# Reworking the hand-over from projection to attention in a graph-attention kernel: the global maximum of the destination scores, the schedule of the spread matmuls, and the exponentials of the last two tiles

A Trainium2 kernel in raw Bass, reviewed for correctness before it was run.

## The reference

~~~python
import numpy as np
import jax
import jax.numpy as jnp
def _softmax(x, axis=-1):
    return jax.nn.softmax(x, axis=axis)
def _gelu(x):
    return jax.nn.gelu(x, approximate=True)
def _silu(x):
    return jax.nn.silu(x)
def _sigmoid(x):
    return jax.nn.sigmoid(x)
def _layernorm(x, axis=-1, eps=1e-05):
    m = jnp.mean(x, axis=axis, keepdims=True)
    v = jnp.var(x, axis=axis, keepdims=True)
    return (x - m) / jnp.sqrt(v + eps)
def _scatter_add(tgt, idx, src, axis=0):
    return tgt.at[idx].add(src)
def _segment_sum(src, seg, n):
    return jax.ops.segment_sum(src, seg, n)
kernel_name = 'mk_adj_preln_d1_adj_r2_539ac5'
def setup_inputs(seed: int=0):
    np.random.seed(seed)
    _w = jnp.asarray
    def _rec_inputs():
        import jax
        import jax.numpy as jnp
        _gk = jax.random.key(seed)
        x = -0.0002928 + 1 * jax.random.normal(jax.random.fold_in(_gk, 1), (4096, 256), jnp.float32)
        _a = jax.random.bernoulli(jax.random.fold_in(_gk, 2), 0.00390625, (4096, 4096))
        adj = _a.astype(jnp.int32)
        return (x, adj)
    x, adj = _rec_inputs()
    def _L0_gnn_setup():
        import jax, jax.numpy as jnp
        import numpy as np
        N = 4096
        IN_F = 256
        OUT_F = 256
        ALPHA = 0.2
        NEG_INF = -9000000000000000.0
        key = jax.random.key(seed)
        k1, k2, k3, k4, k5 = jax.random.split(key, 5)
        x = jax.random.normal(k1, (N, IN_F), dtype=jnp.float32)
        adj = jax.random.randint(k2, (N, N), 0, 2, dtype=jnp.int32)
        W = jax.random.normal(k3, (OUT_F, IN_F), dtype=jnp.float32) / np.sqrt(IN_F)
        a1 = jax.random.normal(k4, (OUT_F,), dtype=jnp.float32) / np.sqrt(2 * OUT_F)
        a2 = jax.random.normal(k5, (OUT_F,), dtype=jnp.float32) / np.sqrt(2 * OUT_F)
        return {'x': x, 'adj': adj, 'W': W, 'a1': a1, 'a2': a2}
    _L0_gnn_all = _L0_gnn_setup()
    _L0_gnn_in = {k: v for k, v in _L0_gnn_all.items() if k in ('W', 'a1', 'a2')}
    del _L0_gnn_all
    return {'x': x, 'adj': adj, 'L0_gnn_W': _L0_gnn_in['W'], 'L0_gnn_a1': _L0_gnn_in['a1'], 'L0_gnn_a2': _L0_gnn_in['a2']}
def reference(x, adj, L0_gnn_W, L0_gnn_a1, L0_gnn_a2):
    import jax
    import jax.numpy as jnp
    def _L0_gnn_ref(x, adj, W, a1, a2):
        import jax, jax.numpy as jnp
        import numpy as np
        N = 4096
        IN_F = 256
        OUT_F = 256
        ALPHA = 0.2
        NEG_INF = -9000000000000000.0
        h = x @ W.T
        src = h @ a1
        dst = h @ a2
        e = jax.nn.leaky_relu(src[:, None] + dst[None, :], negative_slope=ALPHA)
        e = jnp.where(adj == 0, jnp.float32(NEG_INF), e)
        attention = jax.nn.softmax(e, axis=1)
        h_prime = attention @ h
        return h_prime
    h = jnp.maximum(_layernorm(x, axis=-1), 0.0)
    x = x + _L0_gnn_ref(h, adj, L0_gnn_W, L0_gnn_a1, L0_gnn_a2)
    return x
_drawn_inputs = setup_inputs
def setup_inputs(seed=0):
    import zlib
    import numpy as np
    out = dict(_drawn_inputs(seed))
    spreads = {}
    factors = {'L0_gnn_a1': 4.192}
    for name, (base, spread) in spreads.items():
        noise = np.random.default_rng([zlib.crc32(name.encode()), seed]).standard_normal(out[name].shape)
        drawn = base * np.exp(spread * noise) if base else spread * noise
        out[name] = jnp.asarray(drawn.astype(out[name].dtype))
    for name, factor in factors.items():
        out[name] = (out[name] * factor).astype(out[name].dtype)
    return out
~~~

## The kernel before

This version passed the check below.

Parts that the change does not touch are left out, as marked.

~~~python
import concourse.bass as bass
from concourse import mybir
from contextlib import ExitStack
import math
def gat_layer(nc, x, adj, adj_t, w, w_t, a1, a2, out):
    fp32, fp16, u32 = mybir.dt.float32, mybir.dt.float16, mybir.dt.uint32
    ALU, ACT, AX = mybir.AluOpType, mybir.ActivationFunctionType, mybir.AxisListType
    P = 128
    N, F = x.shape
    T = N // P
    KC = F // P
    FW = F + 2
    FD = F + 1
    EPS = 1e-5
    W_PARTS = (slice(0, F), slice(F, FW))
    RB = 8
    NG = T // RB
    WG = RB * P
    HALF = RB // 2
    U = 8
    Q = T // U
    R = 4
    AHEAD = 2
    BUSY_START, BUSY_SUMS, BUSY_SPLIT, BUSY_FIRST = 5, 1, 1, 1
    XB = 4
    CT = 512 // P
    CW = CT * P
    FIRST_PARTS = ((0, 2), (2, 4), (4, 8))
    X_CHUNKS = [(0, 2), (2, 4)] + [(a, a + XB) for a in range(XB, T, XB)]
    BATCHES = [(a, a + 2) for a in range(0, 2 * XB, 2)] + [(a, a + XB) for a in range(2 * XB, T, XB)]
    BATCH_OF = {t: m for m, (a, b) in enumerate(BATCHES) for t in range(a, b)}
    BY_VECTOR = [0, 2]
    BY_SCALAR = [1, 3] + list(range(4, T, 2))
    BY_GPSIMD = list(range(5, T, 2))
    EARLY_V = U
    RN = 8
    HN_UP = 2.0 ** 11
    W_UP = 2.0 ** 15
    P_UP = 2.0 ** 15
    H_DOWN = 2.0 ** -15
    ONE_UP = 2.0 ** 14
    DEN_LOW = 2.0 ** -6 * P_UP * ONE_UP
    DEN_TINY = 1e-30
    NEG_INF = -9e15
    SLOPE = 0.2
    GC = 4
    H_UP = HN_UP * W_UP * H_DOWN
    NORM_TINY = 1e-36
    ctx = ExitStack()
    with ctx:
        def sb(name, shape, dt=fp32):
            return ctx.enter_context(nc.sbuf_tensor(name, shape, dt))
        def sem(name):
            return ctx.enter_context(nc.semaphore(name))
        x_sb = sb("x_sb", [P, T, F])
        h_sb = sb("h_sb", [P, T, FW])
        v_sb = sb("v_sb", [P, T, 2, F + 2], fp16)
        c_row = sb("c_row", [P, N])
        adj_sb = sb("adj_sb", [P, R, WG], u32)
        p_sb = sb("p_sb", [P, R, WG])
        p_hi = sb("p_hi", [P, R, WG], fp16)
        p_lo = sb("p_lo", [P, R, WG], fp16)
        rows_sb = sb("rows_sb", [P, RB, FD])
        ident = sb("ident", [P, P])
        ones = sb("ones", [P, P])
        w_nat = sb("w_nat", [P, KC, F])
        w_f = sb("w_f", [P, KC, FW])
        w_hi = sb("w_hi", [P, KC, FW], fp16)
        w_lo = sb("w_lo", [P, KC, FW], fp16)
        a_rows = sb("a_rows", [2 * KC, P])
        a_sb = sb("a_sb", [P, 2, KC])
        squares = sb("squares", [P, KC, F])
        squares_a = sb("squares_a", [P, 2 * KC])
        sumsq = sb("sumsq", [P, 2])
        norms = sb("norms", [P, 2])
        w_scale = sb("w_scale", [P, 2])
        wa_scale = sb("wa_scale", [P, 1])
        wa_norm = sb("wa_norm", [P, 1])
        norm_tiny = sb("norm_tiny", [P, 1])
        w1_hi = sb("w1_hi", [P, KC, P], fp16)
        w1_lo = sb("w1_lo", [P, KC, P], fp16)
        exp_scale = sb("exp_scale", [P, 5])
        exp_bias = sb("exp_bias", [P, 1])
        den_scale = sb("den_scale", [P, 1])
        stats = sb("stats", [P, T, nc.vector.BN_STATS_DIM])
        moments = sb("moments", [P, T, 2])
        eps_sb = sb("eps_sb", [P, 1])
        std = sb("std", [P, T])
        rstd = sb("rstd", [P, T])
        shift = sb("shift", [P, T])
        hn_sb = sb("hn_sb", [P, RN, F])
        hnt_hi = sb("hnt_hi", [P, KC, R * P], fp16)
        hnt_lo = sb("hnt_lo", [P, KC, R * P], fp16)
        first_hi = sb("first_hi", [P, KC, WG], fp16)
        first_lo = sb("first_lo", [P, KC, WG], fp16)
        d_most = sb("d_most", [P, 1])
        d_lowest = sb("d_lowest", [P, 4])
        gp_args = sb("gp_args", [P, 2, T])
        gp = sb("gp", [P, 2, T])
        g_col = gp[:, 0, :]
        p_scale = gp[:, 1, :]
        c_blocks = sb("c_blocks", [P, T])
        table_ready = sb("table_ready", [P, 1])
        c_col = sb("c_col", [P, T])
        warm = sb("warm", [P, 1])
        den = sb("den", [P, T])
        inv_den = sb("inv_den", [P, T])
        c_turned = sb("c_turned", [T, P])
        den_least = sb("den_least", [P, 1])
        den_low = sb("den_low", [P, 1])
        den_is_low = sb("den_is_low", [P, 1])
        plain_needed = sb("plain_needed", [1, 1], mybir.dt.int32)
# ... lines 113 to 118 left out
        c_flat = nc.dram_tensor("c_flat", [T, P], fp32, kind="Internal").ap()
        ps = ctx.enter_context(nc.psum_tensor("ps", [P, 8, 512], fp32))
        bank_w, bank_n, bank_d, bank_s = 0, 1, 0, 2
        bank_h = 6
        banks_t = (4, 5, 1)
        TB = len(banks_t)
        a_turned = ps[:, bank_h + 1, 0:2 * KC]
        wa_in_psum = ps[:, bank_w, 0:2 * KC].rearrange("p (c n) -> p c n", c=KC)
        x_loaded = [sem(f"x_loaded{m}") for m in range(len(X_CHUNKS))]
        a_loaded = sem("a_loaded")
        a_all_turned = sem("a_all_turned")
# ... lines 130 to 132 left out
        pool_step = sem("pool_step")
        scales_ready = sem("scales_ready")
        w_nat_loaded = sem("w_nat_loaded")
        w_t_loaded = sem("w_t_loaded")
# ... lines 137 to 153 left out
        shift_ready = sem("shift_ready")
        hn_vector_ready = sem("hn_vector_ready")
        hn_scalar_ready = sem("hn_scalar_ready")
        hn_gpsimd_ready = sem("hn_gpsimd_ready")
        hn_turned = sem("hn_turned")
        hnt_hi_ready = sem("hnt_hi_ready")
        hnt_lo_ready = sem("hnt_lo_ready")
        h_done = sem("h_done")
        h_kept = sem("h_kept")
        d_part_ready = sem("d_part_ready")
        d_turned = sem("d_turned")
        c_bias_ready = sem("c_bias_ready")
        gp_args_ready = sem("gp_args_ready")
        d_step = sem("d_step")
        v_hi_early = sem("v_hi_early")
        last_but_one_kept = sem("last_but_one_kept")
        c_exp_ready = sem("c_exp_ready")
        c_col_ready = sem("c_col_ready")
        s_spread = sem("s_spread")
        gp_ready = sem("gp_ready")
        v_hi_ready = sem("v_hi_ready")
        v_lo_ready = sem("v_lo_ready")
        v_ones_ready = sem("v_ones_ready")
        weights_ready = sem("weights_ready")
        p_hi_ready = sem("p_hi_ready")
        p_lo_ready = sem("p_lo_ready")
        slot_free = sem("slot_free")
        rows_done = sem("rows_done")
        rows_kept = sem("rows_kept")
        den_ready = sem("den_ready")
        inv_den_ready = sem("inv_den_ready")
# ... lines 185 to 218 left out
        edges = adj_t.bitcast(u32)
        def turned(part, t):
            ring, first = (hnt_hi, first_hi) if part == "hi" else (hnt_lo, first_lo)
            return first[:, :, t * P:(t + 1) * P] if t < RB else ring[:, :, t % R * P:(t % R + 1) * P]
# ... lines 223 to 226 left out
        def _(sp):
# ... lines 228 to 245 left out
            for g in range(1, NG):
                load_c(g)
                if 1 + g < Q:
                    load_tiles(0, 1 + g, False)
            with sp.Fori(1, NG) as g:
                with sp.Fori(0, Q) as q:
                    load_tiles(g, q, False)
            for k in range(RB):
                sp.wait_ge(out_ready, (NG - 1) * RB + k + 1)
# ... lines 255 to 258 left out
            with sp.If(needed > 0):
# ... lines 260 to 264 left out
                with sp.Fori(0, T) as b:
# ... lines 266 to 269 left out
                    sp.sem_inc(blocks_finished, 1)
        @block.gpsimd
        def _(pool):
            nc.gpsimd.memset(ones[:], 1.0).then_inc(consts_ready, 1)
            nc.gpsimd.memset(eps_sb[:], EPS / HN_UP ** 2).then_inc(consts_ready, 1)
            pool.wait_ge(consts_ready, 2)
            nc.gpsimd.affine_select(out=ident[:], in_=ones[:], compare_op=ALU.is_equal, fill=0.0,
                                    base=0, pattern=[[-1, P]], channel_multiplier=1).then_inc(consts_ready, 1)
            nc.gpsimd.memset(norm_tiny[:], NORM_TINY).then_inc(norm_tiny_ready, 1)
            pool.sem_inc(rows_free, RB)
            nc.gpsimd.memset(v_sb[:, :, 0, F:FD], ONE_UP).then_inc(v_ones_ready, 1)
            for t in BY_GPSIMD:
                pool.wait_ge(shift_ready, BATCH_OF[t] + 1)
                if t >= RN:
                    pool.wait_ge(hn_turned, t - RN + 1)
                nc.gpsimd.tensor_scalar(hn_sb[:, t % RN, :], x_sb[:, t, :], moments[:, t, 0:1], rstd[:, t:t + 1],
                                        ALU.subtract, ALU.mult).then_inc(hn_gpsimd_ready, 1)
                if t == BY_GPSIMD[0]:
                    pool.wait_ge(w_hi_ready, 2)
                    nc.gpsimd.tensor_copy(w1_hi[:], w_hi[:, :, F:F + 1].to_broadcast([P, KC, P])).then_inc(w1_ready, 1)
                if t == BY_GPSIMD[1]:
                    pool.wait_ge(w_lo_ready, 2)
                    nc.gpsimd.tensor_copy(w1_lo[:], w_lo[:, :, F:F + 1].to_broadcast([P, KC, P])).then_inc(w1_ready, 1)
                if t == BY_GPSIMD[2]:
                    pool.wait_ge(norms_ready, 1)
                    nc.gpsimd.tensor_scalar(wa_norm[:], norms[:, 0:1], norms[:, 1:2], W_UP ** 2, ALU.mult, ALU.mult)\
                        .then_inc(pool_step, 1)
                    pool.wait_ge(pool_step, 1)
                    for n, factor in enumerate((-0.8, 0.8, 0.2, -0.2, -0.8 * H_DOWN)):
                        nc.gpsimd.tensor_scalar(exp_scale[:, n:n + 1], wa_norm[:], factor / H_UP, None, ALU.mult)\
                            .then_inc(scales_ready, 1)
                    pool.wait_ge(w_scale_ready, 1)
                    nc.gpsimd.tensor_scalar(den_scale[:], w_scale[:, 0:1], H_UP / ONE_UP / W_UP, None, ALU.mult)\
                        .then_inc(scales_ready, 1)
                    nc.gpsimd.tensor_scalar(den_low[:], w_scale[:, 0:1], DEN_LOW * H_UP / ONE_UP / W_UP, None, ALU.mult)\
                        .then_inc(scales_ready, 1)
            pool.wait_ge(c_blocks_ready, 1)
            for b in range(P // T):
                pool.dma_start(c_flat[:, b * T:(b + 1) * T], c_blocks[b * T:(b + 1) * T, :]).then_inc(c_flat_stored, 16)
# ... lines 309 to 317 left out
        def _(act):
# ... lines 319 to 323 left out
            def keep_h(t):
                act.wait_ge(h_done, t + 1)
                nc.scalar.activation(h_sb[:, t, :], ps[:, bank_h + t % 2, 0:FW], ACT.Copy, scale=H_DOWN)\
                    .then_inc(h_kept, 1)
            def normalise(t):
                act.wait_ge(shift_ready, BATCH_OF[t] + 1)
# ... lines 330 to 336 left out
            def split_hn_hi(t):
                act.wait_ge(hn_turned, t + 1)
                if t >= R:
                    act.wait_ge(h_done, t - R + 1)
                nc.scalar.activation(turned("hi", t), in_chunks(banks_t[t % TB]), ACT.Relu).then_inc(hnt_hi_ready, 1)
            act.wait_ge(consts_ready, 2)
# ... lines 343 to 354 left out
            act.wait_ge(w_scale_ready, 1)
            nc.scalar.activation(w_hi[:, :, 0:F], w_f[:, :, 0:F], ACT.Copy, scale=w_scale[:, 0:1]).then_inc(w_hi_ready, 1)
            std_of(1)
            act.wait_ge(wa_done, 1)
            act.wait_ge(wa_scale_ready, 1)
            nc.scalar.activation(w_hi[:, :, F:FW], wa_in_psum, ACT.Copy, scale=wa_scale[:, 0:1]).then_inc(w_hi_ready, 1)
            normalise(1)
            split_hn_hi(0)
# ... lines 363 to 432 left out
            split_hn_hi(26)
            normalise(28)
            keep_h(24)
            split_hn_hi(27)
            keep_h(25)
            normalise(30)
            split_hn_hi(28)
            keep_h(26)
            keep_h(27)
            split_hn_hi(29)
            split_hn_hi(30)
            keep_h(28)
            split_hn_hi(31)
            keep_h(29)
            nc.scalar.activation(table_ready[:], eps_sb[:], ACT.Exp)
            act.wait_ge(d_part_ready, 1)
            keep_h(T - 1)
            def values_hi(t):
                nc.scalar.activation(v_sb[:, bass.ds(t, 1), 0, 0:F], h_sb[:, bass.ds(t, 1), 0:F], ACT.Copy)\
                    .then_inc(v_hi_ready, 1)
            def exp_c(m):
                k0, k1 = FIRST_PARTS[m]
                bank, column = bank_s + k0 // CT, k0 % CT * P
                act.wait_ge(s_spread, k0 // CT + 1)
                nc.scalar.activation(c_row[:, k0 * P:k1 * P], ps[:, bank, column:column + (k1 - k0) * P], ACT.Exp,
                                     bias=exp_bias[:, 0:1], scale=exp_scale[:, 4:5]).then_inc(c_exp_ready, 1)
            def first_hi_part(m):
                k0, k1 = FIRST_PARTS[m]
                last = m == len(FIRST_PARTS) - 1
                if last:
                    act.wait_ge(weights_ready, 1)
                else:
                    act.wait_ge(part_weights_ready, m + 1)
                nc.scalar.activation(p_hi[:, 0, k0 * P:k1 * P], p_sb[:, 0, k0 * P:k1 * P], ACT.Copy, scale=p_scale[:, 0:1])\
                    .then_inc(p_hi_ready if last else part_hi_ready, 1)
            act.wait_ge(c_bias_ready, 1)
            exp_c(0)
            act.wait_ge(gp_args_ready, 1)
            nc.scalar.activation(gp[:], gp_args[:], ACT.Exp).then_inc(gp_ready, 1)
            exp_c(1)
            exp_c(2)
            act.wait_ge(gp_ready, 1)
            for m in range(len(FIRST_PARTS)):
                first_hi_part(m)
            act.wait_ge(h_kept, T - 1)
            act.wait_ge(last_but_one_kept, 1)
            nc.scalar.activation(c_col[:], h_sb[:, :, F], ACT.Exp, bias=exp_bias[:, 0:1], scale=exp_scale[:, 0:1])\
                .then_inc(c_col_ready, 1)
            def split_hi(u, t, n):
                act.wait_ge(weights_ready, n + (u + 1))
                act.wait_ge(slot_free, n + (u + 1))
                nc.scalar.activation(p_hi[:, u % R, :], p_sb[:, u % R, :], ACT.Copy, scale=p_scale[:, bass.ds(t, 1)])\
                    .then_inc(p_hi_ready, 1)
            def keep_rows(g):
                for k in range(RB):
                    act.wait_ge(rows_free, g * RB + (k + 1))
                    act.wait_ge(rows_done, g * RB + (k + 1))
                    nc.scalar.activation(rows_sb[:, k, :], ps[:, k, 0:FD], ACT.Copy).then_inc(rows_kept, 1)
                act.sem_inc(slot_free, 1)
            def tiles_group0(q, first, last):
                for u in range(U):
                    if u == U - 1 and not last or not first and u < U - 1:
                        values_hi(q * U + (u + 1))
                    if not (first and u == 0):
                        split_hi(u, q * U + u, q * U)
            tiles_group0(0, True, False)
            with act.Fori(1, Q - 1) as q:
                tiles_group0(q, False, False)
            tiles_group0(Q - 1, False, True)
            def tiles_later(g, ahead):
                for u in range(U):
# ... lines 504 to 514 left out
            with act.If(needed > 0):
                act.wait_ge(d_col_turned, 1)
                nc.scalar.activation(c_turned[:], ps[0:T, 0, 0:P], ACT.Copy).then_inc(d_row_kept, 1)
                with act.Fori(0, T) as b:
                    act.wait_ge(scores_ready, b + 1)
                    nc.scalar.activation(scores, scores, ACT.Exp, bias=row_max[:, 1:2], accum_out=row_sum[:])\
                        .then_inc(exp_ready, 1)
        @block.vector
        def _(dve):
            steps = [0]
            def link(instruction):
                steps[0] += 1
                instruction.then_inc(dve_step, 1)
# ... lines 528 to 543 left out
            def split_hn_lo(t):
                dve.wait_ge(hnt_hi_ready, t + 1)
                nc.vector.scalar_tensor_tensor(out=turned("lo", t), in0=in_chunks(banks_t[t % TB]), scalar=0.0,
                                               in1=turned("hi", t), op0=ALU.max, op1=ALU.subtract)\
                    .then_inc(hnt_lo_ready, 1)
            def normalise(t):
                if t >= RN:
# ... lines 551 to 553 left out
            def value_hi(t):
                dve.wait_ge(h_kept, t + 1)
                nc.vector.tensor_copy(v_sb[:, t, 0, 0:F], h_sb[:, t, 0:F]).then_inc(v_hi_early, 1)
            def value_lo(t):
                dve.wait_ge(v_hi_early, t + 1)
# ... lines 559 to 580 left out
            nc.vector.scalar_tensor_tensor(out=w_lo[:, :, 0:F], in0=w_f[:, :, 0:F], scalar=w_scale[:, 0:1],
                                           in1=w_hi[:, :, 0:F], op0=ALU.mult, op1=ALU.subtract).then_inc(w_lo_ready, 1)
            dve.wait_ge(wa_scale_ready, 1)
            dve.wait_ge(w_hi_ready, 2)
            nc.vector.scalar_tensor_tensor(out=w_lo[:, :, F:FW], in0=wa_in_psum, scalar=wa_scale[:, 0:1],
                                           in1=w_hi[:, :, F:FW], op0=ALU.mult, op1=ALU.subtract).then_inc(w_lo_ready, 1)
            normalise(2)
            split_hn_lo(0)
# ... lines 589 to 680 left out
            gather(31)
            value_lo(1)
            rstd_of(9)
            split_hn_lo(25)
            value_lo(2)
            value_lo(3)
            value_hi(6)
            split_hn_lo(26)
            split_hn_lo(27)
            value_lo(4)
            split_hn_lo(28)
            value_lo(5)
            split_hn_lo(29)
            value_hi(7)
            split_hn_lo(30)
            value_lo(6)
            value_lo(7)
            dve.wait_ge(h_kept, T - 3)
            link(nc.vector.tensor_reduce(d_most[:], h_sb[:, 0:T - 3, F + 1], AX.X, ALU.max))
            dve.wait_ge(scales_ready, 7)
            link(nc.vector.tensor_scalar(d_lowest[:, 0:1], d_most[:], exp_scale[:, 0:1], None, ALU.mult))
            split_hn_lo(31)
            dve.wait_ge(h_kept, T - 2)
            nc.vector.scalar_tensor_tensor(out=d_lowest[:, 1:2], in0=h_sb[:, T - 3, F + 1:FW], scalar=exp_scale[:, 0:1],
                                           in1=d_lowest[:, 0:1], op0=ALU.mult, op1=ALU.min).then_inc(d_step, 1)
            dve.wait_ge(h_done, T - 1)
            dve.wait_ge(d_step, 1)
            nc.vector.scalar_tensor_tensor(out=d_lowest[:, 2:3], in0=ps[:, bank_h + (T - 2) % 2, F + 1:FW],
                                           scalar=exp_scale[:, 4:5], in1=d_lowest[:, 1:2],
                                           op0=ALU.mult, op1=ALU.min).then_inc(d_step, 1)
            nc.vector.tensor_scalar(h_sb[:, T - 2, :], ps[:, bank_h + (T - 2) % 2, 0:FW], H_DOWN, None, ALU.mult)\
                .then_inc(last_but_one_kept, 1)
            dve.wait_ge(h_done, T)
            dve.wait_ge(d_step, 2)
            nc.vector.scalar_tensor_tensor(out=d_lowest[:, 3:4], in0=ps[:, bank_h + (T - 1) % 2, F + 1:FW],
                                           scalar=exp_scale[:, 4:5], in1=d_lowest[:, 2:3],
                                           op0=ALU.mult, op1=ALU.min).then_inc(d_part_ready, 1)
            dve.wait_ge(d_turned, 1)
            nc.vector.tensor_reduce(exp_bias[:], ps[:, bank_d, 0:P], AX.X, ALU.min).then_inc(c_bias_ready, 1)
            dve.wait_ge(c_bias_ready, 1)
            dve.wait_ge(h_kept, T - 1)
            dve.wait_ge(last_but_one_kept, 1)
            link(nc.vector.tensor_scalar(gp_args[:, 0, :], h_sb[:, :, F + 1], exp_scale[:, 1:2], exp_bias[:, 0:1],
                                         ALU.mult, ALU.add))
            nc.vector.tensor_scalar(gp_args[:, 1, :], gp_args[:, 0, :], 0.25, math.log(P_UP), ALU.mult, ALU.add)\
                .then_inc(gp_args_ready, 1)
            def values_lo(t, n):
                dve.wait_ge(v_hi_ready, n)
                nc.vector.tensor_tensor(v_sb[:, bass.ds(t, 1), 1, 0:F], h_sb[:, bass.ds(t, 1), 0:F],
                                        v_sb[:, bass.ds(t, 1), 0, 0:F], ALU.subtract).then_inc(v_lo_ready, 1)
            for m, (k0, k1) in enumerate(FIRST_PARTS):
                part = slice(k0 * P, k1 * P)
                dve.wait_ge(c_exp_ready, m + 1)
                if m == 0:
                    dve.wait_ge(gp_ready, 1)
                    dve.wait_ge(adj_loaded[0], 16)
                nc.vector.scalar_tensor_tensor(out=p_sb[:, 0, part], in0=c_row[:, part], scalar=g_col[:, 0:1],
                                               in1=adj_sb[:, 0, part], op0=ALU.max, op1=ALU.min)\
                    .then_inc(weights_ready if m == len(FIRST_PARTS) - 1 else part_weights_ready, 1)
            def edge_weights(u, t, loads, g):
                dve.wait_ge(adj_loaded[u % R], loads)
                nc.vector.scalar_tensor_tensor(out=p_sb[:, u % R, :], in0=c_row[:, bass.ds(g * WG, WG)],
                                               scalar=g_col[:, bass.ds(t, 1)], in1=adj_sb[:, u % R, :],
                                               op0=ALU.max, op1=ALU.min).then_inc(weights_ready, 1)
            def split_lo(u, t, n):
                dve.wait_ge(p_hi_ready, n + (u + 1))
                nc.vector.scalar_tensor_tensor(out=p_lo[:, u % R, :], in0=p_sb[:, u % R, :], scalar=p_scale[:, bass.ds(t, 1)],
                                               in1=p_hi[:, u % R, :], op0=ALU.mult, op1=ALU.subtract)\
                    .then_inc(p_lo_ready, 1)
            def inverses(g, half):
                a = half * HALF
                dve.wait_ge(rows_kept, g * RB + (a + HALF))
                nc.vector.tensor_scalar(den[:, bass.ds(g * RB + a, HALF)], rows_sb[:, a:a + HALF, F], den_scale[:, 0:1],
                                        DEN_TINY, ALU.mult, ALU.max).then_inc(den_ready, 1)
                dve.wait_ge(den_ready, g * 2 + (half + 1))
                nc.vector.reciprocal(inv_den[:, bass.ds(g * RB + a, HALF)], den[:, bass.ds(g * RB + a, HALF)])\
                    .then_inc(inv_den_ready, 1)
                dve.wait_ge(inv_den_ready, g * 2 + (half + 1))
            def rows_out(g, k):
                b = g * RB + k
                nc.vector.scalar_tensor_tensor(out=rows_sb[:, k:k + 1, 0:F], in0=rows_sb[:, k:k + 1, 0:F],
                                               scalar=inv_den[:, bass.ds(b, 1)], in1=x_sb[:, bass.ds(b, 1), :],
                                               op0=ALU.mult, op1=ALU.add).then_inc(out_ready, 1)
            def tiles_group0(q, first):
                for u in range(U):
# ... lines 766 to 770 left out
                    if first and u == 3:
                        dve.wait_ge(c_col_ready, 1)
                        nc.vector.transpose(c_blocks[:], c_col[:]).then_inc(c_blocks_ready, 1)
            def tiles(g, q, first):
                for u in range(U):
                    edge_weights(u, q * U + u, g * (32 * Q) + q * 32 + 16 * (u // R + 1), g)
# ... lines 777 to 784 left out
            with dve.Fori(1, Q) as q:
                tiles_group0(q, False)
            split_lo(U - 1, T - 1, T - U)
            dve.wait_ge(c_row_loaded, 16 * (NG - 1))
# ... lines 789 to 793 left out
            for k in range(0, RB, 2):
# ... lines 795 to 801 left out
                for n in (0, 1):
                    nc.vector.scalar_tensor_tensor(out=rows_sb[:, k + n, 0:F], in0=ps[:, k + n, 0:F],
                                                   scalar=inv_den[:, b + n:b + n + 1], in1=x_sb[:, b + n, :],
                                                   op0=ALU.mult, op1=ALU.add).then_inc(out_ready, 1)
            link(nc.vector.tensor_reduce(den_least[:], den[:], AX.X, ALU.min))
            nc.vector.tensor_tensor(den_is_low[:], den_least[:], den_low[:], ALU.is_lt).then_inc(low_ready, 1)
            dve.wait_ge(low_counted, 1)
            nc.vector.tensor_scalar(plain_needed[:], ps[0:1, 0, 0:1], 1.0, None, ALU.min).then_inc(plain_known, 1)
            dve.wait_ge(plain_known, 1)
            needed = dve.value_load(plain_needed[0:1, 0:1], min_val=0, max_val=1)
            with dve.If(needed > 0):
                link(nc.vector.tensor_scalar(unit[:], wa_norm[:], 1.0 / H_UP, None, ALU.mult))
                nc.vector.tensor_scalar(d_col[:], h_sb[:, :, F + 1], unit[:, 0:1], None, ALU.mult).then_inc(d_col_ready, 1)
                link(nc.vector.tensor_scalar(s_col[:], h_sb[:, :, F], unit[:, 0:1], None, ALU.mult))
                dve.wait_ge(stores_complete, 1)
                dve.wait_ge(d_row_loaded, 16)
                SCORE_STEPS = 8
# ... lines 819 to 848 left out
        def _(pe):
# ... lines 850 to 856 left out
            pe.wait_ge(a_loaded, 32)
            nc.tensor.transpose(a_turned, a_rows[:], ident[0:2 * KC, 0:2 * KC]).then_inc(a_all_turned, 1)
            keep_busy(bank_h, BUSY_SUMS)
            pe.wait_ge(w_nat_loaded, 16)
            pe.wait_ge(a_kept, 1)
            for c in range(KC):
                for o in range(KC):
                    last = nc.tensor.matmul(ps[:, bank_w, 2 * c:2 * c + 2], w_nat[:, o, c * P:(c + 1) * P], a_sb[:, :, o],
                                            start=(o == 0), stop=(o == KC - 1))
                if c == 0:
                    pe.wait_ge(sumsq_ready, 2)
                    nc.tensor.matmul(ps[:, bank_n, 0:2], ones[:], sumsq[:], start=True, stop=True).then_inc(sumsq_summed, 1)
            last.then_inc(wa_done, 1)
            keep_busy(bank_h, BUSY_SPLIT)
            def turn(t):
                for tiles_of, ready in ((BY_VECTOR, hn_vector_ready), (BY_SCALAR, hn_scalar_ready),
                                        (BY_GPSIMD, hn_gpsimd_ready)):
                    if t in tiles_of:
                        pe.wait_ge(ready, tiles_of.index(t) + 1)
                if t >= TB:
                    pe.wait_ge(hnt_lo_ready, t - TB + 1)
                for c in range(KC):
                    last = nc.tensor.transpose(ps[:, banks_t[t % TB], c * P:(c + 1) * P],
                                               hn_sb[:, t % RN, c * P:(c + 1) * P], ident[:])
                last.then_inc(hn_turned, 1)
            def project(t):
                pe.wait_ge(hnt_hi_ready, t + 1)
                if t >= 2:
                    pe.wait_ge(h_kept, t - 1)
                o = ps[:, bank_h + t % 2, 0:FW]
                if t == 0:
                    pe.wait_ge(w_hi_ready, 2)
                for c in range(KC):
                    nc.tensor.matmul(o, turned("hi", t)[:, c, :], w_hi[:, c, :], start=(c == 0), stop=False)
                if t == 0:
                    pe.wait_ge(w_lo_ready, 2)
                for c in range(KC):
                    nc.tensor.matmul(o, turned("hi", t)[:, c, :], w_lo[:, c, :], start=False, stop=False)
                pe.wait_ge(hnt_lo_ready, t + 1)
                for c in range(KC):
                    last = nc.tensor.matmul(o, turned("lo", t)[:, c, :], w_hi[:, c, :],
                                            start=False, stop=(c == KC - 1))
                last.then_inc(h_done, 1)
            def spread_s(m, c):
                part = slice(m * CW, (m + 1) * CW)
                last_chunk = c == KC - 1
                nc.tensor.matmul(ps[:, bank_s + m, :], w1_hi[:, c, :], first_hi[:, c, part], start=(c == 0), stop=False)
                nc.tensor.matmul(ps[:, bank_s + m, :], w1_lo[:, c, :], first_hi[:, c, part], start=False, stop=False)
                last = nc.tensor.matmul(ps[:, bank_s + m, :], w1_hi[:, c, :], first_lo[:, c, part],
                                        start=False, stop=last_chunk)
                if last_chunk:
                    last.then_inc(s_spread, 1)
            turn(0)
            keep_busy(bank_h, BUSY_FIRST)
            turn(1)
            for t in range(T):
                if RB <= t < T - 2:
                    turn(t + 2)
                project(t)
                if t < RB:
                    turn(t + 2)
                if t == RB - 1:
                    pe.wait_ge(w1_ready, 2)
                    spread_s(0, 0)
                    spread_s(0, 1)
            spread_s(1, 0)
            pe.wait_ge(d_part_ready, 1)
            nc.tensor.transpose(ps[:, bank_d, 0:P], d_lowest[:, 3:4].to_broadcast([P, P]), ident[:]).then_inc(d_turned, 1)
            spread_s(1, 1)
            def product(u, t, k, part, v, start, stop):
                width = F if v else FD
                return nc.tensor.matmul(ps[:, k, 0:width], part[:, u % R, k * P:(k + 1) * P],
                                        v_sb[:, bass.ds(t, 1), v, 0:width],
                                        start=start, stop=stop, skip_group_check=True)
            def sums(u, t, n, g, first):
                if not (first and g is None):
                    pe.wait_ge(p_hi_ready, n + (u + 1))
                for k in range(RB):
                    if first and g is None:
                        for m, (k0, _) in enumerate(FIRST_PARTS[:-1]):
                            if k == k0:
                                pe.wait_ge(part_hi_ready, m + 1)
                        if k == FIRST_PARTS[-1][0]:
                            pe.wait_ge(p_hi_ready, 1)
                    if first and g is not None:
                        pe.wait_ge(rows_kept, (g - 1) * RB + (k + 1))
                    product(u, t, k, p_hi, 0, first, False)
                    product(u, t, k, p_hi, 1, False, False)
                pe.wait_ge(p_lo_ready, n + (u + 1))
                for k in range(RB):
                    done = product(u, t, k, p_lo, 0, False, False)
                done.then_inc(slot_free, 1)
            def last_sums(t, n, closing):
                pe.wait_ge(p_lo_ready, n + U)
                for k in range(RB):
                    for u in range(U - closing, U):
                        product(u, t + u, k, p_hi, 0, False, False)
                        product(u, t + u, k, p_hi, 1, False, False)
                        done = product(u, t + u, k, p_lo, 0, False, u == U - 1)
                        if u < U - 1 and k == RB - 1:
                            done.then_inc(slot_free, 1)
                    done.then_inc(rows_done, 1)
            def tiles(g, q, first, last):
                n = q * U if g is None else g * T + q * U
                closing = 1 if g is None else 2
                for u in range(U - closing if last else U):
                    if g is None:
                        pe.wait_ge(v_lo_ready, n + (u + 1))
                    sums(u, q * U + u, n, g, first and u == 0)
                if last:
                    if g is None:
                        pe.wait_ge(v_lo_ready, T)
                    last_sums(q * U, n, closing)
            def group(g):
                tiles(g, 0, True, False)
                with pe.Fori(1, Q - 1) as q:
                    tiles(g, q, False, False)
# ... lines 974 to 978 left out
            pe.wait_ge(low_ready, 1)
            nc.tensor.matmul(ps[0:1, 0, 0:1], den_is_low[:], ones[:, 0:1], start=True, stop=True).then_inc(low_counted, 1)
            pe.wait_ge(plain_known, 1)
            needed = pe.value_load(plain_needed[0:1, 0:1], min_val=0, max_val=1)
            with pe.If(needed > 0):
                pe.wait_ge(d_col_ready, 1)
                nc.tensor.transpose(ps[0:T, 0, 0:P], d_col[:], ident[:]).then_inc(d_col_turned, 1)
                with pe.Fori(0, T) as b:
                    def turn_weights(n):
# ... lines 988 to 1003 left out
def kernel(x, adj, L0_gnn_W, L0_gnn_a1, L0_gnn_a2):
# ... lines 1005 to 1018 left out
    args = [nc.dram_tensor(name, a.shape, mybir.dt.from_np(a.dtype), kind="ExternalInput").ap()
            for name, a in arrays.items()]
    out = nc.dram_tensor("out", arrays["x"].shape, mybir.dt.float32, kind="ExternalOutput").ap()
# ... lines 1022 to 1024 left out
~~~

## The change

The exponentials need the largest destination score over all nodes, and until now that waited for the last projections. The new version takes the scores of the last two tiles from a separate matmul of their turned activations against a broadcast score column, `w2_hi`/`w2_lo`, before those tiles are projected. One reduction over a PSUM bank then joins them with the maximum of the first 30 tiles. The source-score spreads that stood after the projection loop move into it, and the `gp` exponentials are split into tiles 0 to 29 and tiles 30 to 31, so the first attention weights start while the last projections still run.

~~~diff
--- before.py
+++ after.py
@@ -20,12 +20,15 @@
     U = 8
     Q = T // U
     R = 4
     AHEAD = 2
+    LATE = 2
+    SOON = T - LATE
     BUSY_START, BUSY_SUMS, BUSY_SPLIT, BUSY_FIRST = 5, 1, 1, 1
     XB = 4
     CT = 512 // P
     CW = CT * P
+    SPREAD_AFTER = {RB - 1: (0, 0), RB: (0, 1), RB + 2: (1, 0), RB + 4: (1, 1)}
     FIRST_PARTS = ((0, 2), (2, 4), (4, 8))
     X_CHUNKS = [(0, 2), (2, 4)] + [(a, a + XB) for a in range(XB, T, XB)]
     BATCHES = [(a, a + 2) for a in range(0, 2 * XB, 2)] + [(a, a + XB) for a in range(2 * XB, T, XB)]
     BATCH_OF = {t: m for m, (a, b) in enumerate(BATCHES) for t in range(a, b)}
@@ -78,8 +81,10 @@
         wa_norm = sb("wa_norm", [P, 1])
         norm_tiny = sb("norm_tiny", [P, 1])
         w1_hi = sb("w1_hi", [P, KC, P], fp16)
         w1_lo = sb("w1_lo", [P, KC, P], fp16)
+        w2_hi = sb("w2_hi", [P, KC, P], fp16)
+        w2_lo = sb("w2_lo", [P, KC, P], fp16)
         exp_scale = sb("exp_scale", [P, 5])
         exp_bias = sb("exp_bias", [P, 1])
         den_scale = sb("den_scale", [P, 1])
         stats = sb("stats", [P, T, nc.vector.BN_STATS_DIM])
@@ -93,9 +98,10 @@
         hnt_lo = sb("hnt_lo", [P, KC, R * P], fp16)
         first_hi = sb("first_hi", [P, KC, WG], fp16)
         first_lo = sb("first_lo", [P, KC, WG], fp16)
         d_most = sb("d_most", [P, 1])
-        d_lowest = sb("d_lowest", [P, 4])
+        d_up = sb("d_up", [P, 1])
+        d_top = sb("d_top", [P, 1])
         gp_args = sb("gp_args", [P, 2, T])
         gp = sb("gp", [P, 2, T])
         g_col = gp[:, 0, :]
         p_scale = gp[:, 1, :]
@@ -165,9 +171,9 @@
         c_bias_ready = sem("c_bias_ready")
         gp_args_ready = sem("gp_args_ready")
         d_step = sem("d_step")
         v_hi_early = sem("v_hi_early")
-        last_but_one_kept = sem("last_but_one_kept")
+        w2_ready = sem("w2_ready")
         c_exp_ready = sem("c_exp_ready")
         c_col_ready = sem("c_col_ready")
         s_spread = sem("s_spread")
         gp_ready = sem("gp_ready")
@@ -289,8 +295,12 @@
                     nc.gpsimd.tensor_copy(w1_hi[:], w_hi[:, :, F:F + 1].to_broadcast([P, KC, P])).then_inc(w1_ready, 1)
                 if t == BY_GPSIMD[1]:
                     pool.wait_ge(w_lo_ready, 2)
                     nc.gpsimd.tensor_copy(w1_lo[:], w_lo[:, :, F:F + 1].to_broadcast([P, KC, P])).then_inc(w1_ready, 1)
+                if t == BY_GPSIMD[3]:
+                    nc.gpsimd.tensor_copy(w2_hi[:], w_hi[:, :, F + 1:FW].to_broadcast([P, KC, P])).then_inc(w2_ready, 1)
+                if t == BY_GPSIMD[4]:
+                    nc.gpsimd.tensor_copy(w2_lo[:], w_lo[:, :, F + 1:FW].to_broadcast([P, KC, P])).then_inc(w2_ready, 1)
                 if t == BY_GPSIMD[2]:
                     pool.wait_ge(norms_ready, 1)
                     nc.gpsimd.tensor_scalar(wa_norm[:], norms[:, 0:1], norms[:, 1:2], W_UP ** 2, ALU.mult, ALU.mult)\
                         .then_inc(pool_step, 1)
@@ -444,10 +454,8 @@
             keep_h(28)
             split_hn_hi(31)
             keep_h(29)
             nc.scalar.activation(table_ready[:], eps_sb[:], ACT.Exp)
-            act.wait_ge(d_part_ready, 1)
-            keep_h(T - 1)
             def values_hi(t):
                 nc.scalar.activation(v_sb[:, bass.ds(t, 1), 0, 0:F], h_sb[:, bass.ds(t, 1), 0:F], ACT.Copy)\
                     .then_inc(v_hi_ready, 1)
             def exp_c(m):
@@ -464,21 +472,27 @@
                 else:
                     act.wait_ge(part_weights_ready, m + 1)
                 nc.scalar.activation(p_hi[:, 0, k0 * P:k1 * P], p_sb[:, 0, k0 * P:k1 * P], ACT.Copy, scale=p_scale[:, 0:1])\
                     .then_inc(p_hi_ready if last else part_hi_ready, 1)
+            def exp_gp(tiles, n):
+                act.wait_ge(gp_args_ready, n)
+                nc.scalar.activation(gp[:, :, tiles], gp_args[:, :, tiles], ACT.Exp).then_inc(gp_ready, 1)
             act.wait_ge(c_bias_ready, 1)
             exp_c(0)
-            act.wait_ge(gp_args_ready, 1)
-            nc.scalar.activation(gp[:], gp_args[:], ACT.Exp).then_inc(gp_ready, 1)
+            exp_gp(slice(0, SOON), 1)
             exp_c(1)
+            keep_h(T - 2)
+            act.wait_ge(gp_ready, 1)
+            first_hi_part(0)
             exp_c(2)
-            act.wait_ge(gp_ready, 1)
-            for m in range(len(FIRST_PARTS)):
-                first_hi_part(m)
-            act.wait_ge(h_kept, T - 1)
-            act.wait_ge(last_but_one_kept, 1)
+            first_hi_part(1)
+            keep_h(T - 1)
+            first_hi_part(2)
+            exp_gp(slice(SOON, T), 2)
+            act.wait_ge(h_kept, T)
             nc.scalar.activation(c_col[:], h_sb[:, :, F], ACT.Exp, bias=exp_bias[:, 0:1], scale=exp_scale[:, 0:1])\
                 .then_inc(c_col_ready, 1)
+            act.wait_ge(gp_ready, 2)
             def split_hi(u, t, n):
                 act.wait_ge(weights_ready, n + (u + 1))
                 act.wait_ge(slot_free, n + (u + 1))
                 nc.scalar.activation(p_hi[:, u % R, :], p_sb[:, u % R, :], ACT.Copy, scale=p_scale[:, bass.ds(t, 1)])\
@@ -692,39 +706,28 @@
             value_lo(5)
             split_hn_lo(29)
             value_hi(7)
             split_hn_lo(30)
+            split_hn_lo(31)
+            dve.wait_ge(h_kept, SOON - 1)
+            link(nc.vector.tensor_reduce(d_most[:], h_sb[:, 0:SOON - 1, F + 1], AX.X, ALU.max))
+            dve.wait_ge(h_kept, SOON)
+            nc.vector.tensor_scalar(d_up[:], h_sb[:, SOON - 1, F + 1:FW], d_most[:, 0:1], 1 / H_DOWN, ALU.max, ALU.mult)\
+                .then_inc(d_part_ready, 1)
             value_lo(6)
+            dve.wait_ge(d_turned, 1)
+            dve.wait_ge(scales_ready, 7)
+            link(nc.vector.tensor_reduce(d_top[:], ps[:, bank_d, 0:(LATE + 1) * P], AX.X, ALU.max))
+            nc.vector.tensor_scalar(exp_bias[:], d_top[:], exp_scale[:, 4:5], None, ALU.mult).then_inc(c_bias_ready, 1)
+            def args(tiles):
+                link(nc.vector.tensor_scalar(gp_args[:, 0, tiles], h_sb[:, tiles, F + 1], exp_scale[:, 1:2],
+                                             exp_bias[:, 0:1], ALU.mult, ALU.add))
+                nc.vector.tensor_scalar(gp_args[:, 1, tiles], gp_args[:, 0, tiles], 0.25, math.log(P_UP), ALU.mult, ALU.add)\
+                    .then_inc(gp_args_ready, 1)
+            dve.wait_ge(c_bias_ready, 1)
+            dve.wait_ge(h_kept, SOON)
+            args(slice(0, SOON))
             value_lo(7)
-            dve.wait_ge(h_kept, T - 3)
-            link(nc.vector.tensor_reduce(d_most[:], h_sb[:, 0:T - 3, F + 1], AX.X, ALU.max))
-            dve.wait_ge(scales_ready, 7)
-            link(nc.vector.tensor_scalar(d_lowest[:, 0:1], d_most[:], exp_scale[:, 0:1], None, ALU.mult))
-            split_hn_lo(31)
-            dve.wait_ge(h_kept, T - 2)
-            nc.vector.scalar_tensor_tensor(out=d_lowest[:, 1:2], in0=h_sb[:, T - 3, F + 1:FW], scalar=exp_scale[:, 0:1],
-                                           in1=d_lowest[:, 0:1], op0=ALU.mult, op1=ALU.min).then_inc(d_step, 1)
-            dve.wait_ge(h_done, T - 1)
-            dve.wait_ge(d_step, 1)
-            nc.vector.scalar_tensor_tensor(out=d_lowest[:, 2:3], in0=ps[:, bank_h + (T - 2) % 2, F + 1:FW],
-                                           scalar=exp_scale[:, 4:5], in1=d_lowest[:, 1:2],
-                                           op0=ALU.mult, op1=ALU.min).then_inc(d_step, 1)
-            nc.vector.tensor_scalar(h_sb[:, T - 2, :], ps[:, bank_h + (T - 2) % 2, 0:FW], H_DOWN, None, ALU.mult)\
-                .then_inc(last_but_one_kept, 1)
-            dve.wait_ge(h_done, T)
-            dve.wait_ge(d_step, 2)
-            nc.vector.scalar_tensor_tensor(out=d_lowest[:, 3:4], in0=ps[:, bank_h + (T - 1) % 2, F + 1:FW],
-                                           scalar=exp_scale[:, 4:5], in1=d_lowest[:, 2:3],
-                                           op0=ALU.mult, op1=ALU.min).then_inc(d_part_ready, 1)
-            dve.wait_ge(d_turned, 1)
-            nc.vector.tensor_reduce(exp_bias[:], ps[:, bank_d, 0:P], AX.X, ALU.min).then_inc(c_bias_ready, 1)
-            dve.wait_ge(c_bias_ready, 1)
-            dve.wait_ge(h_kept, T - 1)
-            dve.wait_ge(last_but_one_kept, 1)
-            link(nc.vector.tensor_scalar(gp_args[:, 0, :], h_sb[:, :, F + 1], exp_scale[:, 1:2], exp_bias[:, 0:1],
-                                         ALU.mult, ALU.add))
-            nc.vector.tensor_scalar(gp_args[:, 1, :], gp_args[:, 0, :], 0.25, math.log(P_UP), ALU.mult, ALU.add)\
-                .then_inc(gp_args_ready, 1)
             def values_lo(t, n):
                 dve.wait_ge(v_hi_ready, n)
                 nc.vector.tensor_tensor(v_sb[:, bass.ds(t, 1), 1, 0:F], h_sb[:, bass.ds(t, 1), 0:F],
                                         v_sb[:, bass.ds(t, 1), 0, 0:F], ALU.subtract).then_inc(v_lo_ready, 1)
@@ -736,8 +739,11 @@
                     dve.wait_ge(adj_loaded[0], 16)
                 nc.vector.scalar_tensor_tensor(out=p_sb[:, 0, part], in0=c_row[:, part], scalar=g_col[:, 0:1],
                                                in1=adj_sb[:, 0, part], op0=ALU.max, op1=ALU.min)\
                     .then_inc(weights_ready if m == len(FIRST_PARTS) - 1 else part_weights_ready, 1)
+            dve.wait_ge(h_kept, T)
+            args(slice(SOON, T))
+            dve.wait_ge(gp_ready, 2)
             def edge_weights(u, t, loads, g):
                 dve.wait_ge(adj_loaded[u % R], loads)
                 nc.vector.scalar_tensor_tensor(out=p_sb[:, u % R, :], in0=c_row[:, bass.ds(g * WG, WG)],
                                                scalar=g_col[:, bass.ds(t, 1)], in1=adj_sb[:, u % R, :],
@@ -905,8 +911,20 @@
                 last = nc.tensor.matmul(ps[:, bank_s + m, :], w1_hi[:, c, :], first_lo[:, c, part],
                                         start=False, stop=last_chunk)
                 if last_chunk:
                     last.then_inc(s_spread, 1)
+            def spread_d():
+                pe.wait_ge(w2_ready, 2)
+                pe.wait_ge(hnt_lo_ready, T)
+                part = slice(SOON % R * P, (SOON % R + LATE) * P)
+                o = ps[:, bank_d, 0:LATE * P]
+                for c in range(KC):
+                    nc.tensor.matmul(o, w2_hi[:, c, :], hnt_hi[:, c, part], start=(c == 0), stop=False)
+                    nc.tensor.matmul(o, w2_lo[:, c, :], hnt_hi[:, c, part], start=False, stop=False)
+                    nc.tensor.matmul(o, w2_hi[:, c, :], hnt_lo[:, c, part], start=False, stop=(c == KC - 1))
+                pe.wait_ge(d_part_ready, 1)
+                nc.tensor.transpose(ps[:, bank_d, LATE * P:(LATE + 1) * P], d_up[:, 0:1].to_broadcast([P, P]), ident[:])\
+                  .then_inc(d_turned, 1)
             turn(0)
             keep_busy(bank_h, BUSY_FIRST)
             turn(1)
             for t in range(T):
@@ -916,14 +934,12 @@
                 if t < RB:
                     turn(t + 2)
                 if t == RB - 1:
                     pe.wait_ge(w1_ready, 2)
-                    spread_s(0, 0)
-                    spread_s(0, 1)
-            spread_s(1, 0)
-            pe.wait_ge(d_part_ready, 1)
-            nc.tensor.transpose(ps[:, bank_d, 0:P], d_lowest[:, 3:4].to_broadcast([P, P]), ident[:]).then_inc(d_turned, 1)
-            spread_s(1, 1)
+                if t in SPREAD_AFTER:
+                    spread_s(*SPREAD_AFTER[t])
+                if t == SOON - 1:
+                    spread_d()
             def product(u, t, k, part, v, start, stop):
                 width = F if v else FD
                 return nc.tensor.matmul(ps[:, k, 0:width], part[:, u % R, k * P:(k + 1) * P],
                                         v_sb[:, bass.ds(t, 1), v, 0:width],
~~~

## The check

The check is the build for the chip, then a run in the instruction-level simulator with its race detector on. The run must end, and the outputs must be finite and agree with the reference within bounds. The ways it can end:

A. it passes
B. a data race: two accesses to the same memory (SBUF, PSUM or DRAM) that nothing orders, a PSUM bank conflict among them
C. a semaphore race: a wait that different increments can meet, or an increment or clear that is not ordered with a wait and can change what the wait sees
D. deadlock or hang: instructions wait on each other for ever, whether the build finds the cycle, the simulator stops, or the run times out
E. NaN or inf turns up in an output or on the way
F. wrong values: finite, but they differ from the reference by more than the check allows
G. a read of memory that was never written or still holds another tile's data, or an access out of bounds
H. the build refuses the kernel: no space, an operand or instruction that the hardware rules do not allow, or a check of the builder such as low-precision accumulation
I. the chip stops the program with an error

## The review, before the run

Constants: T=32, R=4, RB=8, SOON=30, LATE=2. Projection uses banks 6 and 7, turns use 4, 5 and 1, spreads use 2 and 3, and `bank_d` is 0.

**Deadlock around `spread_d`.**
- It runs after `project(29)` and waits for `hnt_lo_ready` 32. `turn(31)` was issued before `project(29)`.
- `split_hn_hi(31)` needs `h_done` 28 and follows `keep_h(28)`, which needs `project(28)`. `split_hn_lo(31)` now precedes every late `h_kept` wait on the Vector engine.
- `d_part_ready` needs `h_kept` 30, so `keep_h(29)`, so `project(29)`, which is already issued. No cycle.
- `project(30)` needs `h_kept` 29 and `project(31)` needs 30. Both are met before Scalar blocks on `c_bias_ready`.

**Deadlock between Scalar and Vector afterwards.**
- Scalar: `exp_c(0)`, `exp_gp` 1, `exp_c(1)`, `keep_h(30)`, part 0, `exp_c(2)`, part 1, `keep_h(31)`, part 2, `exp_gp` 2.
- Vector: `args(0:30)`, `value_lo(7)`, weights m=0, 1, 2, then `h_kept` 32, `args(30:32)`, `gp_ready` 2.
- m=2 needs `exp_c(2)`, which waits only behind part 0 and so m=0. `keep_h(31)` waits behind part 1 and so m=1. `gp_args_ready` 2 needs `h_kept` 32, incremented earlier on Scalar. Closed.

**Bank 0.**
- The old users are the two reads of `wa_in_psum`. Pool copies `w2` after waiting `w_hi_ready` 2 and `w_lo_ready` 2, and PE waits `w2_ready` 2, so both reads are over.
- The group on columns 0:256 stops before the transpose writes 256:384. By the Trainium skill's "PSUM — Partial Sum Buffer", a new start clears bits and leaves data. `turn` already relies on this.
- The reduction reads exactly the 384 written columns after `d_turned`.
- Attention reuses bank 0 after `part_hi_ready` 1. `first_hi_part(0)` follows `c_bias_ready`, which follows the linked reduction.

**Other banks.**
- The bank 2 and 3 groups stay open across turns and projections, but those write only other banks. `spread_s` reads `first_hi`/`first_lo`, which are never overwritten; `project(7)` has waited for all eight tiles.
- Bank 3 is reused at k=3, after `part_hi_ready` 2; `exp_c(2)` precedes part 1 on Scalar.
- Banks 6 and 7 are reused behind `p_hi_ready` 1; both late `keep_h` calls precede part 2. Vector no longer reads them, so dropping Scalar's `d_part_ready` wait is safe.

**Ring slots.** `SOON % R * P` is 256, so the slice is 256:512, tiles 30 and 31. No later tile replaces them.

**`h_sb` and `gp`.**
- `h_kept` now reaches 32, all from Scalar in order. `act.wait_ge(h_kept, T)` guards `c_col` and `values_hi`.
- Vector reads tiles 0:29, then 29, then 0:30, while Scalar can write only later rows.
- `gp` and `gp_args` are split into disjoint columns. The dynamic reads of `g_col` and `p_scale` come after `gp_ready` 2 on both engines.
- `exp_bias` is read only after `c_bias_ready`. Delaying the `scales_ready` 7 wait is fine, since `exp_scale[:, 4:5]` is first used after it.

**Semaphores.** `w2_ready` and `gp_ready` each get two increments from one engine, and `gp_args_ready` two from Vector. No increments from different engines compete.

**Numerics.**
- `d_up` multiplies by 2^15, exactly undoing `H_DOWN`, so all 384 columns share PSUM units. `exp_scale[:, 4:5]` holds -0.8·`H_DOWN`, so the bias is -0.8 times the maximum, as before.
- The separate matmul uses the same three hi/lo products. A rounding difference could push g just above 1, where `ALU.min` with the edge cuts it: an error near 1e-6.
- The bias is common to c, g and `p_scale`, so it cancels in the normalised row.

**Space and shapes.** Listed tensors come to about 207 KB per partition. The two new ones add 1 KB, under about 208 KiB. The moving operand is [128, 256] fp16 and the output fits one bank.

The place that deserves least trust is the interleaved Scalar order, where program order alone puts `exp_c(2)` and the late `keep_h` calls ahead of the increments that PE waits for before its reuse of banks 3, 6 and 7. The earlier version relied on the same ordering for bank 3.

Chances: A 88%, B 4%, C 1%, D 2%, E 0.5%, F 2%, G 1%, H 1%, I 0.5%.

Forecast: A.

## The result

The version passed the check.

## An earlier try

An earlier version of this change failed with a data race:

~~~text
PsumBankConflict: PSUM bank conflict (core 0): DVE READ(ps) and the earlier Activation READ(ps) both use PSUM bank 7, partitions 0-31, and nothing orders them: the earlier instruction is Activation instruction #97 and engine DVE is only synchronized with Activation instructions through #96. Two engines may not access one 2048-byte PSUM bank within the same 32-partition quadrant at the same time, reads included and whether or not their bytes overlap (here partitions 0-127 on Activation and 0-127 on DVE): the bank is one single-ported RAM per partition and the hardware does not arbitrate. On trn2 the NEFF runs to completion and NRT reports TRAINIUM_NC_ERROR_TYPE_PSUM_COLLISION (NRT_EXEC_COMPLETED_WITH_ERR, code 1004), a colliding read can return corrupted data and a colliding Activation or DVE write is mostly dropped; measured for every pairing of a PE write, an Activation read or write and a DVE read or write in one block, clean across quadrants and across banks. Order the two with a semaphore wait, or put them on different banks. (neuron-cc's scheduler fences such pairs, in a pass concourse does not run; Tile serializes the accesses to each PSUM bank.)
[cut]
~~~

From that version to this one:

~~~diff
--- before.py
+++ after.py
@@ -93,19 +93,19 @@
         std = sb("std", [P, T])
         rstd = sb("rstd", [P, T])
         shift = sb("shift", [P, T])
         hn_sb = sb("hn_sb", [P, RN, F])
         hnt_hi = sb("hnt_hi", [P, KC, R * P], fp16)
         hnt_lo = sb("hnt_lo", [P, KC, R * P], fp16)
         first_hi = sb("first_hi", [P, KC, WG], fp16)
         first_lo = sb("first_lo", [P, KC, WG], fp16)
         d_most = sb("d_most", [P, 1])
-        d_up = sb("d_up", [P, 2])
+        d_up = sb("d_up", [P, 1])
         d_top = sb("d_top", [P, 1])
         gp_args = sb("gp_args", [P, 2, T])
         gp = sb("gp", [P, 2, T])
         g_col = gp[:, 0, :]
         p_scale = gp[:, 1, :]
         c_blocks = sb("c_blocks", [P, T])
         table_ready = sb("table_ready", [P, 1])
         c_col = sb("c_col", [P, T])
         warm = sb("warm", [P, 1])
@@ -704,21 +704,20 @@
             value_lo(4)
             split_hn_lo(28)
             value_lo(5)
             split_hn_lo(29)
             value_hi(7)
             split_hn_lo(30)
             split_hn_lo(31)
             dve.wait_ge(h_kept, SOON - 1)
             link(nc.vector.tensor_reduce(d_most[:], h_sb[:, 0:SOON - 1, F + 1], AX.X, ALU.max))
-            link(nc.vector.tensor_scalar(d_up[:, 0:1], d_most[:], 1 / H_DOWN, None, ALU.mult))
-            dve.wait_ge(h_done, SOON)
-            nc.vector.tensor_scalar(d_up[:, 1:2], ps[:, bank_h + (SOON - 1) % 2, F + 1:FW], d_up[:, 0:1], None, ALU.max)\
+            dve.wait_ge(h_kept, SOON)
+            nc.vector.tensor_scalar(d_up[:], h_sb[:, SOON - 1, F + 1:FW], d_most[:, 0:1], 1 / H_DOWN, ALU.max, ALU.mult)\
                 .then_inc(d_part_ready, 1)
             value_lo(6)
             dve.wait_ge(d_turned, 1)
             dve.wait_ge(scales_ready, 7)
             link(nc.vector.tensor_reduce(d_top[:], ps[:, bank_d, 0:(LATE + 1) * P], AX.X, ALU.max))
             nc.vector.tensor_scalar(exp_bias[:], d_top[:], exp_scale[:, 4:5], None, ALU.mult).then_inc(c_bias_ready, 1)
             def args(tiles):
                 link(nc.vector.tensor_scalar(gp_args[:, 0, tiles], h_sb[:, tiles, F + 1], exp_scale[:, 1:2],
                                              exp_bias[:, 0:1], ALU.mult, ALU.add))
@@ -917,19 +916,19 @@
                 pe.wait_ge(w2_ready, 2)
                 pe.wait_ge(hnt_lo_ready, T)
                 part = slice(SOON % R * P, (SOON % R + LATE) * P)
                 o = ps[:, bank_d, 0:LATE * P]
                 for c in range(KC):
                     nc.tensor.matmul(o, w2_hi[:, c, :], hnt_hi[:, c, part], start=(c == 0), stop=False)
                     nc.tensor.matmul(o, w2_lo[:, c, :], hnt_hi[:, c, part], start=False, stop=False)
                     nc.tensor.matmul(o, w2_hi[:, c, :], hnt_lo[:, c, part], start=False, stop=(c == KC - 1))
                 pe.wait_ge(d_part_ready, 1)
-                nc.tensor.transpose(ps[:, bank_d, LATE * P:(LATE + 1) * P], d_up[:, 1:2].to_broadcast([P, P]), ident[:])\
+                nc.tensor.transpose(ps[:, bank_d, LATE * P:(LATE + 1) * P], d_up[:, 0:1].to_broadcast([P, P]), ident[:])\
                   .then_inc(d_turned, 1)
             turn(0)
             keep_busy(bank_h, BUSY_FIRST)
             turn(1)
             for t in range(T):
                 if RB <= t < T - 2:
                     turn(t + 2)
                 project(t)
                 if t < RB:
~~~

## Why

**Banks 6 and 7, where the earlier try failed.** In the earlier try, Vector waited `h_done` 30 and then read `ps[:, bank_h + (SOON - 1) % 2, F + 1:FW]`. Since 29 % 2 = 1 and `bank_h` is 6, that is bank 7.

Scalar's `keep_h(29)` reads the same bank after the same `h_done` 30. Both readers followed the producer, and nothing ordered one after the other. Vector had already waited `h_kept` 29, so `keep_h(0)` to `keep_h(28)` were closed and only `keep_h(29)` was left. The tool named bank 7, a DVE read and an Activation read.

The passing version waits `dve.wait_ge(h_kept, SOON)` and reads `h_sb[:, SOON - 1, F + 1:FW]`. In this hand-over Vector now touches neither projection bank (it reads all eight banks again only for the last rows of the output). This also makes it safe to drop Scalar's `act.wait_ge(d_part_ready, 1)`, which the version before the change needed because Vector read tile 31 from PSUM.

Changing only the wait would probably also have ordered the reads (not run). PE reaches `project(31)`, the next writer of bank 7, only after the `d_part_ready` wait in `spread_d`.

**Units of the maximum.** `h_sb` holds the scores times `H_DOWN` = 2^-15, while columns 0 to 255 of bank 0 hold unscaled PSUM scores. `1 / H_DOWN, ALU.max, ALU.mult` scales back by an exact power of two. Without that factor the first 30 tiles would be 32768 times too small in the reduction. Wherever their true maximum is the larger, `g` would exceed 1 and `ALU.min` against the edge would cut it, giving wrong weights (not run).

**Bank 0.** The group on columns 0 to 255 closes before the transpose writes 256 to 383. The reduction of 384 columns waits `d_turned`, which sits on that transpose, the last PE write to bank 0 before the reduction. Attention writes bank 0 after `part_hi_ready` 1, which follows `c_bias_ready` and so the reduction.

**Deadlock in `spread_d`.** In Vector's code `split_hn_lo(31)` stands before `dve.wait_ge(d_turned, 1)`. In PE's code `pe.wait_ge(hnt_lo_ready, T)` stands before the transpose that raises `d_turned`. Had the split stood after the `d_turned` wait, Vector would wait for the transpose and PE for the split (not run).

**Deadlock over the last two tiles.** In Vector's code the weights loop stands before `dve.wait_ge(h_kept, T)`. In Scalar's code `first_hi_part(1)`, which needs Vector's second part of weights, stands before `keep_h(T - 1)`. With the `h_kept` wait placed before the loop, Vector would wait for `keep_h(31)` and Scalar for the weights (not run).

**Reuse of banks 2, 3, 6 and 7 by attention.** PE waits `part_hi_ready` 2 before k = 2 and 3, and `p_hi_ready` 1 before k = 4 to 7.
- On Scalar, `exp_c(1)` and `exp_c(2)`, the last readers of banks 2 and 3, precede `first_hi_part(1)`.
- Both late `keep_h` calls precede `first_hi_part(2)`.
- Moving `keep_h(T - 1)` behind `first_hi_part(2)` would let PE's k = 7 write meet Scalar's read of bank 7 (not run).

**Split exponentials.** `gp` and `gp_args` are written in columns 0:30 and 30:32. Both engines wait `gp_ready` 2 before reading columns by a loop index.

**Not settled.** Only the bank 7 ordering has a failing run beside it. The other slips are read from the code. The rest of `link` and several loops are left out above, and no timing is shown.

## On a chip

The Trainium skill's "ScalarE: Activation LUTs" gives a measured `exp` error of up to 165 ULP for inputs in [1,2). Nothing shown is a run on a chip, and nothing shown tells whether the new schedule is faster there.

## The review in hindsight

The forecast was right. The deciding step was "Vector no longer reads them, so dropping Scalar's `d_part_ready` wait is safe." The earlier try failed exactly there: Vector still read bank 7 beside `keep_h(29)`. The note that the `h_kept` increments all come from Scalar, in order, is the other half, because it makes `h_kept` 30 a sound guard for the read of `h_sb`. The deadlock walk also placed each wait correctly, including `split_hn_lo(31)` ahead of the late waits.

One step in the numerics is too short. "The bias is common to c, g and `p_scale`, so it cancels in the normalised row" does not hold where `ALU.min` cuts `g`. With `g` at most 1, a cut on `c` applies to every edge of the row alike and still cancels; if the maximum came out too low, the cut on `g` would not. What protects the result is that the separate scores of the last two tiles use the same products as the projection, and that `1 / H_DOWN` restores the units. The review states both of these separately.

The place it trusted least was Scalar's order against PE's reuse of banks 3, 6 and 7. That is a sound choice, but the known failure in this area was between two readers, Vector and Scalar.

## What to carry to other kernels

When a change lets a second engine read a PSUM bank, check it against the other readers as well as the writer. Two engines that both wait for the same matmul are not ordered with each other by that wait, and the Trainium skill's "PSUM — Partial Sum Buffer" counts read against read as a collision. Reading the copy already kept in SBUF, behind the semaphore of that copy, takes that read off the bank. Check then which scale the copy applied, and whether the values it is joined with carry the same one.
